# A change to a kernel

A Trainium2 kernel in Tile for eight cores. Each change is traced through the code before it is run; then its result is given, and at the end why.

## The inputs

From the reference program:

~~~python
kernel_name = 'mk_seq_postln_d1_jaxref_r2_9bd3cb'
~~~

The reference program's inputs, by name, type and shape, before any split over the cores:

~~~text
L0_attn_x: bfloat16 [4, 2048, 512]
L0_attn_band_importance: bfloat16 [1, 1024]
L0_attn_Wq: bfloat16 [512, 512]
L0_attn_bq: bfloat16 [512]
L0_attn_Wk: bfloat16 [512, 512]
L0_attn_bk: bfloat16 [512]
L0_attn_Wv: bfloat16 [512, 512]
L0_attn_bv: bfloat16 [512]
L0_attn_Wo: bfloat16 [512, 512]
L0_attn_bo: bfloat16 [512]
L0_attn_gamma: bfloat16 [512]
L0_attn_beta: bfloat16 [512]
L0_ffn_weight: bfloat16 [512, 512]
~~~

## The kernel

This version passes the check below.

~~~python
import numpy as np
from contextlib import ExitStack
from concourse import mybir
import concourse.bass as bass
BF = mybir.dt.bfloat16
F16 = mybir.dt.float16
I32 = mybir.dt.int32
F32 = mybir.dt.float32
ACT = mybir.ActivationFunctionType
OP = mybir.AluOpType
AX = mybir.AxisListType
ET = mybir.EngineType
D = 512
L = 2048
LB = 1024
HG = 4
KT = 16
QBS = [(0, 256), (256, 256), (512, 256), (768, 128), (896, 128)]
SCALE = 1.0 / float(np.sqrt(32.0))
EPS = 1e-5
SAFE = 60.0
RND = 192.0
RS = 1.0 / float(np.sqrt(512.0))
def input_shard_spec():
    return {"L0_attn_x": (("core_a", "core_b"), None, None)}
def _hadamard():
    h = np.array([[1.0]])
    while h.shape[0] < D:
        h = np.block([[h, h], [h, -h]])
    return h
class Jobs:
    STEP = 1810
    def __init__(self):
        self.items = []
        self.now = 0
        self.cur = 0
        self.done = set()
        self.dve = 0
        self.bank = 0
        self.spent = 0
        self.acc = 0
    def add(self, name, gen, lane=None, cost=1050, after=0, deps=()):
        self.items.append([name, gen, after, lane, cost, deps])
    def _step(self, item):
        try:
            pe, evac, rest, item[4], *later = next(item[1])
        except StopIteration:
            self.done.add(item[0]); print("JOB", item[0], self.now/1000)
            self.items.remove(item)
            return
        self.spent += pe
        self.cur += pe
        self.dve = max(self.dve, self.cur + 100) + evac
        if pe:
            self.bank = self.dve + 150
        self.dve += rest
        item[2] = self.dve + 150 + sum(later)
    def begin(self, taken):
        self.now += self.STEP
        self.cur = self.now + taken
    def fill(self, limit, wait, cap):
        end = self.now + limit
        while True:
            lanes, pick, at = set(), None, end
            for it in self.items:
                if it[3] is not None and it[3] in lanes or not self.done.issuperset(it[5]):
                    continue
                lanes.add(it[3])
                if not it[4]:
                    if it[2] <= end and self.dve - self.cur <= cap:
                        pick, at = it, self.cur
                        break
                    continue
                t = max(self.cur, it[2], self.bank)
                if t + it[4] <= end and t < at and t <= self.cur + wait and self.dve - t - it[4] <= cap + 300:
                    pick, at = it, t
            if pick is None:
                break
            self.cur = at
            self._step(pick)
    def need(self, name):
        while name not in self.done:
            self._step(next(it for it in self.items if it[0] == name))
    def flush(self):
        while self.items:
            self._step(self.items[0])
def kernel(tc, ins, outs):
    nc = tc.nc
    x = ins["L0_attn_x"]
    out = outs[0][:, :, :].flatten_outer_dims().rearrange("(r i p) d -> i p r d", r=8, p=128)
    ident_d = nc.inline_tensor(np.eye(128).astype(mybir.dt.np(BF)), name="ident_c")
    had_d = nc.inline_tensor(_hadamard().astype(mybir.dt.np(F16)), name="hada_c")
    with ExitStack() as st:
        E = st.enter_context
        cst = E(tc.sbuf_pool(name="cst", bufs=1))
        pp = E(tc.sbuf_pool(name="pp", bufs=12))
        wk = E(tc.sbuf_pool(name="wk", bufs=1))
        sm = E(tc.sbuf_pool(name="sm", bufs=4))
        gt = E(tc.sbuf_pool(name="gt", bufs=2))
        S_ps = E(tc.psum_pool(name="S_ps", bufs=3))
        A_ps = E(tc.psum_pool(name="A_ps", bufs=1))
        X_ps = E(tc.psum_pool(name="X_ps", bufs=1))
        manual = tc.manual_schedule(engines={ET.PE, ET.Activation, ET.DVE, ET.Pool, ET.SP})
        manual.__enter__()
        V, A, G, T = nc.vector, nc.scalar, nc.gpsimd, nc.tensor
        ident = cst.tile([128, 128], BF, name="ident")
        xr = cst.tile([128, 8, D], BF, name="xr")
        wf = cst.tile([128, 4, D], BF, name="wf")
        mwork = gt.tile([128, 8, D], BF, name="every")
        bcol = cst.tile([128, 3, 4], BF, name="bcol")
        wT = {n: cst.tile([128, 4, D], BF, name="wT_" + n) for n in "kqvof"}
        xT = cst.tile([128, 4, L], BF, name="xT")
        wkey = {"k": "L0_attn_Wk", "q": "L0_attn_Wq", "v": "L0_attn_Wv", "o": "L0_attn_Wo"}
        half = nc.sync.partition_id() % 2
        start = [half * 1024, 1024 - half * 1024]
        def load_wT(n, a, b):
            nc.sync.dma_start_transpose(out=wT[n][:, :, a:b], in_=ins[wkey[n]][a:b, :])
        def load_xT(a, b):
            o, r = a // 1024, a % 1024
            nc.sync.dma_start_transpose(out=xT[:, :, a:b], in_=x[0, bass.ds(start[o] + r, b - a), :])
        nc.scalar.dma_start(out=ident[:], in_=ident_d[:, :])
        wkq = gt.tile([128, 8, D], BF, name="every")
        for i, n in enumerate("kqv"):
            nc.scalar.dma_start(out=wkq[:, i, :], in_=ins[wkey[n]][0:128, :])
        work = mwork[0:1, 0:3, :].rearrange("p a d -> p (a d)")
        nc.gpsimd.dma_start(out=work[:, 0:LB], in_=ins["L0_attn_band_importance"][:, :])
        for i, nm in enumerate(("L0_attn_bk", "L0_attn_bq", "L0_attn_bv")):
            nc.gpsimd.dma_start(out=bcol[:, i, :], in_=ins[nm][:].rearrange("(c p) -> p c", p=128))
        ident16 = cst.tile([128, 128], F16, name="ident16")
        load_xT(0, 256)
        load_xT(256, 512)
        load_xT(512, 1024)
        load_xT(1024, 1536)
        load_xT(1536, 2048)
        for n in "kqv":
            load_wT(n, 128, 512)
        load_wT("o", 0, 512)
        nc.sync.dma_start(out=wf[:], in_=ins["L0_ffn_weight"][:, :].rearrange("(c p) d -> p c d", p=128))
        nc.sync.dma_start(out=xr[:], in_=x[0, bass.ds(start[0], 1024), :].rearrange("(t p) d -> p t d", p=128))
        hada_t = cst.tile([128, 4, D], F16, name="hada_t")
        nc.sync.dma_start(out=hada_t[:], in_=had_d[:, :].rearrange("(c p) d -> p c d", p=128))
        bc = cst.tile([128, 3, D], BF, name="bc")
        gamma, beta, bo_b = bc[:, 0, :], bc[:, 1, :], bc[:, 2, :]
        for i, nm in enumerate(("L0_attn_gamma", "L0_attn_beta", "L0_attn_bo")):
            nc.sync.dma_start(out=bc[:, i, :], in_=ins[nm][:].rearrange("(a d) -> a d", a=1).broadcast_to([128, D]))
        kT = cst.tile([128, HG, L], BF, name="kT")
        qT = cst.tile([128, HG, 1024], BF, name="qT")
        v = cst.tile([128, KT, 16, 33], BF, name="v")
        mcol = cst.tile([128, KT], F32, name="mcol")
        one = cst.tile([1, 1], BF, name="one")
        G.memset(one[:], 1.0)
        G.tensor_copy(ident16[:], ident[:])
        bqk = cst.tile([128, 2, 4], F32, name="bqk")
        wide = [False]
        def side(dt):
            if wide[0]:
                t = S_ps.tile([128, 1024], F32, name="S")
                f = t[:, 0:512]
            else:
                t = X_ps.tile([128, 512], F32, name="side")
                f = t[:, :]
            return f if dt == F32 else f.bitcast(dt)
        def f_tr(oc):
            def g():
                ps = side(BF)
                for c in range(4):
                    T.transpose(ps[:, c * 128:(c + 1) * 128], wf[:, oc, c * 128:(c + 1) * 128], ident[:])
                V.tensor_copy(wT["f"][:, :, oc * 128:(oc + 1) * 128], ps[:, 0:512].rearrange("p (c k) -> p c k", c=4))
                yield 280, 330, 0, 0
            return g()
        def proj_job(n, hg, a, b, act=False):
            dst, bi = (kT, 0) if n == "k" else (qT, 1)
            def g():
                ps = side(F32)[:, 0:b - a]
                for c in range(4):
                    T.matmul(ps, lhsT=wT[n][:, c, hg * 128:(hg + 1) * 128], rhs=xT[:, c, a:b], start=c == 0, stop=c == 3)
                if act:
                    A.activation(dst[:, hg, a:b], ps, ACT.Identity, bias=bqk[:, bi, hg:hg + 1])
                else:
                    V.tensor_scalar(dst[:, hg, a:b], ps, bqk[:, bi, hg:hg + 1], None, op0=OP.add)
                yield 2 * (b - a), 600, 0, 0
            return g()
        def v_job(hg, k4):
            def g():
                ps = side(F32)
                for i in range(4):
                    kt = k4 * 4 + i
                    for c in range(4):
                        T.matmul(ps[:, i * 128:(i + 1) * 128], lhsT=xT[:, c, kt * 128:(kt + 1) * 128], rhs=wT["v"][:, c, hg * 128:(hg + 1) * 128], start=c == 0, stop=c == 3)
                V.tensor_tensor(v[:, k4 * 4:(k4 + 1) * 4, hg * 4:(hg + 1) * 4, 0:32], ps.rearrange("p (i h d) -> p i h d", i=4, h=4),
                                mcol[:, k4 * 4:(k4 + 1) * 4].unsqueeze(2).unsqueeze(3).broadcast_to([128, 4, 4, 32]), op=OP.mult)
                yield 1100, 600, 0, 0
            return g()
        keep = mwork[0:1, 5:7, :].rearrange("p a d -> p (a d)")
        def mask_top():
            top = cst.tile([1, 8], BF, name="top8")
            G.memset(work[:, LB:LB + 8], 3.0e38)
            V.max(out=top[:], in_=work[:, 0:LB])
            V.memset(top[:, 3:8], 3.0e38)
            V.match_replace(out=work[:, 0:LB + 8], in_to_replace=top[:], in_values=work[:, 0:LB + 8], imm_value=-3.3e38)
            V.tensor_scalar(keep, work[:, 0:LB], -3.2e38, None, op0=OP.is_gt)
        def mask_job():
            ps = side(F32)
            for kt in range(8):
                T.matmul(ps[:, kt:kt + 1], lhsT=keep[:, kt * 128:(kt + 1) * 128], rhs=one[:], start=True, stop=True)
            mnat = cst.tile([128, 24], F32, name="mnat")
            V.memset(mnat[:], 1.0)
            V.tensor_copy(mnat[:, 0:8], ps[:, 0:8])
            V.tensor_copy(mnat[:, 16:24], ps[:, 0:8])
            hv = V.partition_id() % 2
            V.tensor_copy(mcol[:], mnat[:, bass.ds(hv * 8, 16)])
            G.tensor_copy(v[:, :, :, 32], mcol[:].unsqueeze(2).broadcast_to([128, KT, 16]))
            yield 560, 600, 300, 0
        top2 = cst.tile([128, 2, 4], F32, name="top2")
        ones4 = cst.tile([128, 4], BF, name="ones4")
        G.memset(ones4[:], 0.0)
        for h in range(4):
            G.memset(ones4[32 * h:32 * h + 32, h:h + 1], 1.0)
        def bound_job(hg):
            sq = [wk.tile([128, 1024], BF, name="sq%d" % i, tag="xa%d" % i) for i in range(3)]
            for i in range(3):
                src = qT[:, hg, :] if i == 2 else kT[:, hg, i * 1024:(i + 1) * 1024]
                G.tensor_tensor(sq[i][:], src, src, op=OP.mult)
            yield 0, 0, 0, 700, 9000
            ps = side(F32)
            for i in range(24):
                T.matmul(ps[:, i * 4:(i + 1) * 4], lhsT=sq[i // 8][:, (i % 8) * 128:(i % 8 + 1) * 128], rhs=ones4[:], start=True, stop=True)
            V.tensor_reduce(top2[:, 0, hg:hg + 1], ps[:, 0:64], axis=AX.X, op=OP.max)
            V.tensor_reduce(top2[:, 1, hg:hg + 1], ps[:, 64:96], axis=AX.X, op=OP.max)
            yield 700, 500, 0, 0
        flag = cst.tile([1, 1], I32, name="flag")
        def flag_job():
            mine = cst.tile([128, 2], F32, name="mine")
            V.tensor_reduce(mine[:], top2[:], axis=AX.X, op=OP.max)
            every = cst.tile([128, 8, 2], F32, name="tops")
            with tc.collective(replica_groups=[list(range(8))], shared_outs=[every[:]], sems=1) as cc:
                (recv,) = cc.sems
                cc.remote_dma_broadcast_einops(every[:], mine[:], remote_sem=recv, repeat="R p f -> S p R f")
                cc.wait_inc(recv, 16, acquire=[every[:]])
            yield 0, 0, 200, 0, 15000
            m2 = cst.tile([128, 2], BF, name="m2")
            with nc.allow_low_precision("a bound with a wide margin"):
                V.tensor_reduce(m2[:], every[:].rearrange("p r f -> p f r"), axis=AX.X, op=OP.max)
            yield 0, 0, 200, 200
            ps = side(F32)
            for i in range(2):
                T.matmul(ps[0:1, i * 128:(i + 1) * 128], lhsT=m2[:, i:i + 1], rhs=ident[:], start=True, stop=True)
            t2 = cst.tile([1, 4], F32, name="t2")
            V.tensor_reduce(t2[:, 0:2], ps[0:1, 0:256].rearrange("p (i k) -> p i k", i=2), axis=AX.X, op=OP.max)
            V.tensor_tensor(t2[:, 2:3], t2[:, 0:1], t2[:, 1:2], op=OP.mult)
            V.tensor_scalar(t2[:, 3:4], t2[:, 2:3], (SAFE / SCALE) ** 2, None, op0=OP.is_le)
            V.tensor_scalar(flag[:], t2[:, 3:4], -1.0, 1.0, op0=OP.mult, op1=OP.add)
            yield 200, 400, 500, 0
        J = Jobs()
        wide[0] = True
        junk = cst.tile([128, 512], BF, name="junk")
        V.memset(junk[:], 0.0)
        jexp = sm.tile([128, 1], F32, name="jexp")
        A.activation(jexp[:], junk[:, 0:1], ACT.Exp)
        acc = [A_ps.tile([128, 512], F32, name="acc")]
        def warm(n):
            for _ in range(n):
                T.matmul(acc[0][:, 264:512], lhsT=ident[:], rhs=junk[:, 0:248], start=True, stop=True, skip_group_check=True)
        def w_first(i, n):
            ps = side(BF)
            for c in range(4):
                T.transpose(ps[:, c * 128:(c + 1) * 128], wkq[:, i, c * 128:(c + 1) * 128], ident[:])
            A.copy(wT[n][:, :, 0:128], ps[:, 0:512].rearrange("p (c k) -> p c k", c=4))
        for _ in range(5):
            T.matmul(acc[0][:], lhsT=junk[:, 0:128], rhs=junk[:], start=True, stop=True)
        w_first(0, "k")
        w_first(1, "q")
        warm(4)
        G.tensor_copy(bqk[:], bcol[:, 0:2, :])
        mask_top()
        for g in (proj_job("k", 0, 0, 256, True), proj_job("q", 0, 0, 256, True)):
            for _ in g:
                pass
        w_first(2, "v")
        warm(2)
        J.add("k0a", proj_job("k", 0, 256, 512))
        J.done.add("k00")
        J.add("mask", mask_job())
        J.add("v00", v_job(0, 0))
        J.add("k01", proj_job("k", 0, 512, 1024))
        J.add("v01", v_job(0, 1))
        J.add("k02", proj_job("k", 0, 1024, 1536))
        J.add("v02", v_job(0, 2))
        J.add("k03", proj_job("k", 0, 1536, 2048))
        J.add("v03", v_job(0, 3))
        J.add("q0b", proj_job("q", 0, 256, 512))
        J.add("q0c", proj_job("q", 0, 512, 1024))
        J.add("b0", bound_job(0), lane="b", cost=0, deps=["k0%d" % i for i in range(4)] + ["q0b", "q0c"])
        cb = cst.tile([128, D], F32, name="cb")
        def o_job():
            bvr = wk.tile([128, 4, 128], BF, name="bvr", tag="tr0")
            G.tensor_copy(bvr[:], bcol[:, 2, :].unsqueeze(2).broadcast_to([128, 4, 128]))
            ps = side(F32)
            for c in range(4):
                T.matmul(ps, lhsT=bvr[:, c, :], rhs=wT["o"][:, c, :], start=c == 0, stop=c == 3)
            V.tensor_tensor(cb[:], ps, bo_b, op=OP.add)
            yield 1050, 600, 0, 0
        def f_job():
            for oc in range(4):
                wq = wf
                s = sm.tile([128, 4], F32, name="fs")
                V.tensor_reduce(s[:, 0:1], wq[:, oc, :], axis=AX.X, op=OP.add, apply_absolute_value=True)
                V.tensor_scalar(s[:, 1:2], s[:, 0:1], 1.0 / D, 1e-5, op0=OP.mult, op1=OP.max)
                V.tensor_scalar(s[:, 2:3], s[:, 1:2], 0.5, None, op0=OP.mult)
                V.tensor_scalar(s[:, 3:4], s[:, 1:2], -0.5, None, op0=OP.mult)
                a = wk.tile([128, D], BF, name="qq0")
                b = wk.tile([128, D], BF, name="qq1")
                V.tensor_scalar(a[:], wq[:, oc, :], s[:, 2:3], s[:, 1:2], op0=OP.is_gt, op1=OP.mult)
                V.tensor_scalar(b[:], wq[:, oc, :], s[:, 3:4], s[:, 1:2], op0=OP.is_lt, op1=OP.mult)
                V.tensor_tensor(wq[:, oc, :], a[:], b[:], op=OP.subtract)
                yield 0, 0, 2400, 280
                yield from f_tr(oc)
        for hg in range(1, 4):
            J.add("k%d0" % hg, proj_job("k", hg, 0, 512))
            J.add("q%da" % hg, proj_job("q", hg, 0, 512))
            J.add("v%d0" % hg, v_job(hg, 0))
            for i in range(1, 4):
                J.add("k%d%d" % (hg, i), proj_job("k", hg, i * 512, (i + 1) * 512))
                J.add("v%d%d" % (hg, i), v_job(hg, i))
            J.add("q%dc" % hg, proj_job("q", hg, 512, 1024))
            J.add("b%d" % hg, bound_job(hg), lane="b", cost=0, deps=["k%d%d" % (hg, i) for i in range(4)] + ["q%da" % hg, "q%dc" % hg])
            if hg == 2:
                J.add("o", o_job())
                J.add("f", f_job(), cost=0, after=45000)
        ctx = {}
        tail = [False]
        def rstd(mv, n):
            r = sm.tile([128, 4, 2], F32, name="rstd")
            var = mv[:, 0:n, 1]
            V.tensor_scalar(r[:, 0, 0:n], var, EPS, None, op0=OP.add)
            V.tensor_scalar(r[:, 1, 0:n], var, EPS, -0.5, op0=OP.add, op1=OP.mult)
            V.tensor_scalar(r[:, 2, 0:n].bitcast(I32), r[:, 0, 0:n].bitcast(I32), -0.5, float(0x5F3759DF), op0=OP.mult, op1=OP.add)
            for _ in range(2):
                V.tensor_tensor(r[:, 3, 0:n], r[:, 2, 0:n], r[:, 2, 0:n], op=OP.mult)
                V.tensor_tensor(r[:, 3, 0:n], r[:, 3, 0:n], r[:, 1, 0:n], op=OP.mult)
                V.scalar_tensor_tensor(r[:, 2, 0:n], r[:, 3, 0:n], 1.5, r[:, 2, 0:n], op0=OP.add, op1=OP.mult)
            return [r[:, 2, k:k + 1] for k in range(n)]
        def stats(src, mv):
            s6 = sm.tile([128, 6], F32, name="s6")
            V.bn_stats(out=s6[:], in_=src)
            V.bn_aggr(out=mv, in_=s6[:])
        def send(t, o):
            every = gt.tile([128, 8, D], BF, name="every")
            with tc.collective(replica_groups=[list(range(8))], shared_outs=[every[:]], sems=1) as cc:
                (recv,) = cc.sems
                cc.remote_dma_broadcast_einops(every[:], o, remote_sem=recv, repeat="R p f -> S p R f")
                cc.wait_inc(recv, 16, acquire=[every[:]])
            nc.sync.dma_start(out=out[t], in_=every[:])
        def post_job(t0, n, cx, xrow, emit):
            def w(shape, dt, nm, tag=None):
                tag = tag or nm
                return [wk.tile(shape, dt, name=nm + str((t0 + k) % 4), tag=tag + str((t0 + k) % 4)) for k in range(n)]
            def moments(nm):
                return sm.tile([128, 2, 2], F32, name=nm)
            K = range(n)
            xa = w([128, D], F32, "xa")
            y, z = w([128, D], F32, "y"), w([128, D], F32, "z")
            for k in K:
                G.tensor_tensor(xa[k][:], xrow(k), cb[:], op=OP.add)
            mv1, mv2, mv3 = moments("mv1"), moments("mv2"), moments("mv3")
            cT = w([128, 4, 128], BF, "cT", "tr")
            for k in K:
                ps = side(BF)
                for c in range(4):
                    T.transpose(ps[:, c * 128:(c + 1) * 128], cx[:, k, c * 128:(c + 1) * 128], ident[:])
                V.tensor_copy(cT[k][:], ps[:, 0:512].rearrange("p (c k) -> p c k", c=4))
                yield 280, 330, 0, 280 if k < n - 1 else 1050
            for k in K:
                ps = side(F32)
                for c in range(4):
                    T.matmul(ps, lhsT=cT[k][:, c, :], rhs=wT["o"][:, c, :], start=c == 0, stop=c == 3)
                V.tensor_tensor(y[k][:], ps, xa[k][:], op=OP.add)
                G.tensor_tensor(xa[k][:], xrow(k), beta, op=OP.add)
                stats(y[k][:], mv1[:, k, :])
                yield 1050, 600, 750, 1050 if k < n - 1 else 0
            r1 = rstd(mv1, n)
            yield 0, 0, 1300, 0
            for k in K:
                V.scalar_tensor_tensor(y[k][:], y[k][:], mv1[:, k, 0:1], gamma, op0=OP.subtract, op1=OP.mult)
                V.scalar_tensor_tensor(z[k][:], y[k][:], r1[k], xa[k][:], op0=OP.mult, op1=OP.add)
                stats(z[k][:], mv2[:, k, :])
                yield 0, 0, 2100, 0
            r2 = rstd(mv2, n)
            x1 = w([128, D], F16, "x1")
            for k in K:
                V.tensor_scalar(x1[k][:], z[k][:], mv2[:, k, 0:1], r2[k], op0=OP.subtract, op1=OP.mult)
            yield 0, 0, 1300 + 470 * n, 280
            zT = w([128, 4, 128], F16, "zT", "tr")
            for k in K:
                ps = side(F16)
                for c in range(4):
                    T.transpose(ps[:, c * 128:(c + 1) * 128], x1[k][:, c * 128:(c + 1) * 128], ident16[:])
                V.tensor_copy(zT[k][:], ps[:, 0:512].rearrange("p (c k) -> p c k", c=4))
                yield 280, 330, 0, 280 if k < n - 1 else 1050
            f = [sm.tile([128, 4], F32, name="f4") for _ in K]
            qq = w([128, D], BF, "qq")
            for k in K:
                ps = side(F32)
                for c in range(4):
                    T.matmul(ps, lhsT=zT[k][:, c, :], rhs=hada_t[:, c, :], start=c == 0, stop=c == 3)
                V.tensor_reduce(f[k][:, 0:1], ps, axis=AX.X, op=OP.max, apply_absolute_value=True)
                V.tensor_scalar(f[k][:, 1:2], f[k][:, 0:1], RS, 1e-5, op0=OP.mult, op1=OP.max)
                V.reciprocal(f[k][:, 2:3], f[k][:, 1:2])
                V.tensor_scalar(f[k][:, 2:3], f[k][:, 2:3], 7.0 * RS, None, op0=OP.mult)
                V.tensor_scalar(qq[k][:], ps, f[k][:, 2:3], RND, op0=OP.mult, op1=OP.add)
                V.tensor_scalar(f[k][:, 3:4], f[k][:, 1:2], 1.0 / 7.0, None, op0=OP.mult)
                yield 1050, 1900, 70, 1050 if k < n - 1 else 280
            qTt = w([128, 4, 128], BF, "qTt", "tr")
            for k in K:
                ps = side(BF)
                for c in range(4):
                    T.transpose(ps[:, c * 128:(c + 1) * 128], qq[k][:, c * 128:(c + 1) * 128], ident[:])
                V.tensor_scalar(qTt[k][:], ps[:, 0:512].rearrange("p (c k) -> p c k", c=4), RND, 7.0, op0=OP.subtract, op1=OP.min)
                yield 280, 450, 0, 280 if k < n - 1 else 1050
            for k in K:
                ps = side(F32)
                for c in range(4):
                    T.matmul(ps, lhsT=qTt[k][:, c, :], rhs=wT["f"][:, c, :], start=c == 0, stop=c == 3)
                V.scalar_tensor_tensor(y[k][:], ps, f[k][:, 3:4], x1[k][:], op0=OP.mult, op1=OP.add)
                stats(y[k][:], mv3[:, k, :])
                yield 1050, 600, 750, 1050 if k < n - 1 else 0
            r3 = rstd(mv3, n)
            o = w([128, D], BF, "o", "qq")
            for k in K:
                (V if tail[0] else G).tensor_scalar(o[k][:], y[k][:], mv3[:, k, 0:1], r3[k], op0=OP.subtract, op1=OP.mult)
            yield 0, 0, 1300, 0
            for k in K:
                emit(k, o[k][:])
            yield 0, 0, 0, 0
        J.add("flag", flag_job(), cost=0, deps=["b0", "b1", "b2", "b3"])
        order = [(0, 0), (0, 1), (0, 2), (1, 0), (1, 1), (2, 0), (3, 0), (2, 1), (3, 1), (1, 2), (2, 2), (3, 2)] + [(hg, qb) for qb in (3, 4) for hg in range(4)]
        steps = []
        for hg, qb in order:
            nk = 512 // QBS[qb][1]
            for k0 in range(0, KT, nk):
                steps.append((hg, qb, k0, nk))
        P = {}
        def qk(s):
            hg, qb, k0, nk = steps[s]
            q0, qn = QBS[qb]
            if hg == 0 and qb == 0 and k0 < 4:
                if k0 == 2:
                    J.need("k0a")
            else:
                J.need("k%d%d" % (hg, (k0 + nk - 1) // 4))
            if (hg, qb) != (0, 0):
                J.need("q%d%s" % (hg, ("b" if hg == 0 else "a") if q0 + qn <= 512 else "c"))
            Sx = [S_ps.tile([128, 1024], F32, name="S") for _ in range(2)]
            for k in range(nk):
                kt = k0 + k
                for h in range(4):
                    T.matmul(Sx[h // 2][:, (h % 2) * 512 + k * qn:(h % 2) * 512 + (k + 1) * qn], lhsT=kT[32 * h:32 * h + 32, hg, kt * 128:(kt + 1) * 128],
                             rhs=qT[32 * h:32 * h + 32, hg, q0:q0 + qn], start=True, stop=True, tile_position=(32 * h, 0))
            for hh in range(2):
                p = pp.tile([128, 1024], BF, name="p")
                A.activation(p[:], Sx[hh][:], ACT.Exp, scale=SCALE)
                P[s, hh] = p
        def av(s):
            hg, qb, k0, nk = steps[s]
            q0, qn = QBS[qb]
            if k0 == 0 and s:
                acc[0] = A_ps.tile([128, 512], F32, name="acc")
            nq = qn // 128
            a = acc[0][:, 0:nq * 132].rearrange("p (t h d) -> p t h d", t=nq, h=4)
            J.need("v%d%d" % (hg, k0 // 4))
            for k in range(nk):
                kt = k0 + k
                for h in range(4):
                    for t in range(nq):
                        o = (h % 2) * 512 + k * qn + t * 128
                        T.matmul(a[:, t, h, :], lhsT=P[s, h // 2][:, o:o + 128], rhs=v[:, kt, hg * 4 + h, :],
                                 start=kt == 0 and t == 0 and h == 0, stop=kt == KT - 1, skip_group_check=True)
            if k0 + nk == KT:
                if hg == 0:
                    ctx[qb] = wk.tile([128, nq, D], BF, name="ctx%d" % qb)
                rc = sm.tile([128, 2, 4], F32, name="rc")
                V.reciprocal(rc[:, 0:nq, :], a[:, :, :, 32])
                V.tensor_tensor(ctx[qb][:, :, hg * 128:(hg + 1) * 128].rearrange("p t (h d) -> p t h d", h=4), a[:, :, :, 0:32],
                                rc[:, 0:nq, :].unsqueeze(3).broadcast_to([128, nq, 4, 32]), op=OP.mult)
                if hg == 3:
                    J.need("o")
                    J.need("f")
                    for b in range(4):
                        J.need("b%d" % b)
                    J.add("post%d" % (q0 // 128), post_job(q0 // 128, nq, ctx[qb], lambda k: xr[:, q0 // 128 + k, :], lambda k, o: send(q0 // 128 + k, o)), lane="post%d" % (q0 // 256 % 2), cost=280)
        def ends(s):
            return steps[s][2] + steps[s][3] == KT
        def warm_keep(s):
            J.spent -= 350
            if steps[s][2] + steps[s][3] < KT:
                while J.spent < -300 and J.cur < J.now + 1500:
                    T.matmul(acc[0][:, 264:512], lhsT=ident[:], rhs=junk[:, 0:248], start=False, stop=True, skip_group_check=True)
                    J.spent += 130
                    J.cur += 130
            J.spent = max(min(J.spent, 400), -400)
        N = len(steps)
        nav = 0
        first = {0: ("k0a", "mask"), 1: ("v00", "k01"), 2: ("v01",), 3: ("k02",), 4: ("v02",), 5: ("k03",), 6: ("v03",)}
        qk(0)
        for n in first.pop(0):
            J.need(n)
        for s in range(N):
            if s == 6:
                wide[0] = False
            if s + 1 < N:
                qk(s + 1)
            for n in first.pop(s + 1, ()):
                J.need(n)
            J.begin(500)
            k = 0
            if s < 8:
                while nav + 6 - s // 3 <= s + 1 and k < 2:
                    av(nav)
                    nav += 1
                    k += 1
                J.bank = J.dve = J.cur
                J.fill(2000, 2000, 1200)
            else:
                behind = nav < s - 2
                cap = 250 if any(ends(a) for a in range(nav, min(nav + 3, N))) else 1200
                J.fill(2020 - (410 if behind else 0), 250, cap)
                while nav < s and (J.cur + 410 <= J.now + 1950 or nav < s - 2):
                    if steps[nav][2] == 0 and J.cur < J.acc and nav >= s - 2:
                        break
                    av(nav)
                    nav += 1
                    J.cur += 410
                    if ends(nav - 1):
                        J.dve = J.acc = max(J.dve, J.cur) + 600
                J.fill(2020, 2000, cap)
                warm_keep(nav - 1)
        while nav < N:
            av(nav)
            nav += 1
        J.need("flag")
        unsafe = nc.values_load(flag[0:1, 0:1], min_val=0, max_val=1)
        wide[0] = True
        tail[0] = True
        J.flush()
        manual.__exit__(None, None, None)
        wide[0] = False
        with tc.If(unsafe > 0):
            again = xT[:, 0:2, :].rearrange("p c (a d) -> p (c a) d", d=D)
            mrow = xT[0:1, 2, :]
            mcb = sm.tile([128, KT], BF, name="mcb")
            V.tensor_copy(mcb[:], mcol[:])
            for i in range(4):
                ps = side(F32)
                for k in range(4):
                    T.matmul(ps[0:1, k * 128:(k + 1) * 128], lhsT=mcb[:, i * 4 + k:i * 4 + k + 1], rhs=ident[:], start=True, stop=True)
                V.tensor_scalar(mrow[:, i * 512:(i + 1) * 512], ps[0:1, :], 1.0, 3.0e38, op0=OP.subtract, op1=OP.mult)
            onerow = junk[0:1, 0:128]
            V.memset(onerow, 1.0)
            with tc.For_i(0, 8, 1) as t:
                cxf = wk.tile([128, 1, D], BF, name="cxf", tag="ctx3")
                qs = wk.tile([128, HG, 128], BF, name="qs", tag="ctx4")
                V.tensor_copy(qs[:], qT[:, :, bass.ds(t * 128, 128)])
                for hd in range(16):
                    hg, h = hd // 4, hd % 4
                    S = [S_ps.tile([128, 1024], F32, name="S") for _ in range(2)]
                    m = sm.tile([128, 4], F32, name="rowmax")
                    for i in range(2):
                        for u in range(2):
                            o = S[i][:, u * 512:(u + 1) * 512]
                            a = i * 1024 + u * 512
                            T.matmul(o, lhsT=onerow, rhs=mrow[:, a:a + 512], start=True, stop=False)
                            T.matmul(o, lhsT=qs[32 * h:32 * h + 32, hg, :], rhs=kT[32 * h:32 * h + 32, hg, a:a + 512], start=False, stop=True, tile_position=(32 * h, 0))
                        V.tensor_reduce(m[:, i:i + 1], S[i][:], axis=AX.X, op=OP.max)
                    V.tensor_tensor(m[:, 2:3], m[:, 0:1], m[:, 1:2], op=OP.max)
                    V.tensor_scalar(m[:, 3:4], m[:, 2:3], -SCALE, None, op0=OP.mult)
                    a = A_ps.tile([128, 512], F32, name="acc")
                    for i in range(2):
                        p = pp.tile([128, 1024], BF, name="p")
                        A.activation(p[:], S[i][:], ACT.Exp, scale=SCALE, bias=m[:, 3:4])
                        ps = side(BF)
                        for k in range(8):
                            T.transpose(ps[:, k * 128:(k + 1) * 128], p[:, k * 128:(k + 1) * 128], ident[:])
                        pT = pp.tile([128, 1024], BF, name="p")
                        V.tensor_copy(pT[:], ps)
                        for k in range(8):
                            T.matmul(a[:, 0:33], lhsT=pT[:, k * 128:(k + 1) * 128], rhs=v[:, i * 8 + k, hd, :], start=i == 0 and k == 0, stop=i == 1 and k == 7)
                    rc = sm.tile([128, 1], F32, name="rc1")
                    V.reciprocal(rc[:], a[:, 32:33])
                    V.tensor_scalar(cxf[:, 0, hd * 32:(hd + 1) * 32], a[:, 0:32], rc[:], None, op0=OP.mult)
                for _ in post_job(0, 1, cxf, lambda k: xr[:, bass.ds(t, 1), :].rearrange("p a d -> p (a d)"),
                                  lambda k, o: V.tensor_copy(again[:, bass.ds(t, 1), :].rearrange("p a d -> p (a d)"), o)):
                    pass
            for t in range(8):
                o = wk.tile([128, D], BF, name="again", tag="qq%d" % (t % 4))
                V.tensor_copy(o[:], again[:, t, :])
                send(t, o[:])
~~~

## The check

Each version is built for the chip and then run in the instruction-level simulator with its race detector on. The run must end, and the outputs must be finite and agree with the reference within bounds. A version can fail by a data race, a semaphore race, a deadlock, NaN or inf, wrong values, a read of memory that it has not written, or a refusal by the build. The simulator fills memory that was never written with NaN and refuses most reads of bytes that still belong to an earlier tile. Tile gives a tile its slot at its first write; tiles of one tag take their slots in the order in which the code first writes them, while other ready work may be reordered; a deadlock over slots is found when the kernel is built.

## Change 1, to the kernel above

~~~diff
--- before.py
+++ after.py
@@ -18,7 +18,7 @@
 QBS = [(0, 256), (256, 256), (512, 256), (768, 128), (896, 128)]
 SCALE = 1.0 / float(np.sqrt(32.0))
 EPS = 1e-5
-SAFE = 60.0
+SAFE = 0.0
 RND = 192.0
 RS = 1.0 / float(np.sqrt(512.0))
 def input_shard_spec():
@@ -45,7 +45,7 @@
         try:
             pe, evac, rest, item[4], *later = next(item[1])
         except StopIteration:
-            self.done.add(item[0]); print("JOB", item[0], self.now/1000)
+            self.done.add(item[0])
             self.items.remove(item)
             return
         self.spent += pe
~~~

### Trace

1. The diff, hunk by hunk.
   - `SAFE = 60.0` becomes `0.0`. Its only use is the `is_le` threshold in `flag_job`, which feeds `flag`, `unsafe` and `tc.If(unsafe > 0)`.
   - `_step` loses a host-side `print`. No tile, bank, semaphore or shape is touched.

2. The print. `self.done.add(item[0])` and the removal from `items` remain, so job order is unchanged. Closed.

3. The threshold. `(SAFE / SCALE) ** 2` is 0.0, a legal immediate. `t2[:, 2:3]` is the product of two maxima of sums of squares, positive for ordinary data. `is_le` gives 0, then `0 * -1.0 + 1.0` gives 1, so `flag` = 1. The fallback was built before too, but it now runs.

4. Can cores disagree and strand the collectives in `send`? Every core reduces the same `every[:]` after `cc.wait_inc(recv, 16, ...)`, so all eight hold the same flag. The loop's emit is a local copy. The eight sends follow in a Python loop, t = 0..7, on all cores. Closed.

5. Is the scratch still live? `again` is xT chunks 0-1, viewed as [128, 8, 512]. `mrow` is partition 0 of chunk 2, 2048 wide. The last xT readers are the projection and v jobs, flushed by then. The two scratch areas do not overlap. `onerow` is rewritten to 1.0 after the last warm matmul. Tile tracks these hazards.

6. Mask values. `mcb` is 0/1. For i = 0..3, four [1,128] products against `ident` fill 512 columns of `ps`. `(ps - 1) * 3e38` gives 0 or -3e38, finite in bf16. A masked score is about -3e38, and scaled about -5.3e37. `bias=m[:, 3:4]` subtracts the scaled row maximum, so exp gives 0 there and at most 1 elsewhere. No inf appears. The denominator, v column 32, counts only kept keys and includes the maximum's 1.

7. Loop trips. At t = 0, `qs` takes qT columns 0-127; at t = 7, columns 896-1023. At hd = 0, hg = 0 and h = 0; at hd = 6, hg = 1 and h = 2; at hd = 15, hg = 3 and h = 3. Each S tile is two banks. Eight BF transposes fill 1024 two-byte slots, exactly the X bank. The AV group starts at i = k = 0, ends at i = 1, k = 7, and owns the acc bank alone. All 512 columns of `cxf` are written before `post_job` reads them.

8. PSUM across row tiles. The mask matmul has K = 1 and names no `tile_position`; the score matmul then adds into the same bank with `tile_position=(32 * h, 0)`. For h = 1..3, are these two row tiles writing one bank? The Trainium skill's PSUM page says different row tiles of one tiling mode collide on one bank × quadrant, and Tile gives two TensorE instructions queue order only. If the first is placed as a 32-row tile at 0, the hazard is real. If it runs as a full-array matmul, its rows include 32h and the skill's measured case of one tiling mode does not match. The printed lines do not give the default placement. The suspicion stays open as a possible data race.

9. Arithmetic of that pair. The mask matmul has `start=True` over all 512 columns, and the score has `start=False`. The skill's TensorE page says matmuls start and finish in program order, so in the absence of a collision the sum is right.

10. Repeated epilogue. `post_job(0, 1, ...)` reuses xa0, y0, z0, tr0, x10 and qq0, each written before it is read. `tail[0]` is True, so o is made on VectorE. `xrow` picks xr row t, and xr, cb, wT and hada_t are unchanged. `again[:, t, :]` gets each result and is then sent to `out[t]`, the same place the fast path wrote. Both writes go through Tile-tracked sync DMAs, and the second is from the same formula with a maximum subtracted. Values agree closely.

11. Space and build. No tile or instruction is added, and only an immediate changes. The slot plan is that of the version above.

12. Weighing. The fallback's masks, softmax, slices and sends compute the reference result, and the cores agree on the branch. The riskiest access is the score matmul accumulating over the mask matmul's bank; only TensorE's program order closes it, and the unseen default tile of the K = 1 matmul leaves a data race possible. No certain fault was found, so a pass is somewhat more likely, with B the leading alternative.

Verdict before the run: it passes the check (chance of passing: 60 in 100).

### Result

The version failed with a data race.

~~~text
concourse.bass_interp.WorkerRaceCondition: Worker process crashed during simulation: 1 (exit code 1), 2 (exit code 1), 3 (exit code 1), 4 (exit code 1), 5 (exit code 1), 6 (exit code 1), 7 (exit code 1), 8 (exit code 1)
Worker 1 raised bass_rust.PsumBankConflict: PSUM bank conflict (core 0): PE WRITE(S_5975) and the earlier PE WRITE(S_5975) both use PSUM bank 2, partitions 0-31, and nothing orders them: the earlier instruction is PE instruction #8176 and engine PE is only synchronized with PE instructions through #8158. PSUM collision: two Tensor Engine matmuls from different row tiles (stationary operands at SBUF partitions 0 and 32, tiling mode 32x128) write the same PSUM bank quadrant (partitions 0-127 and 0-127) without ordering. The PE array runs different row tiles of one tiling mode concurrently; on tr [cut]
Prior Instruction I-5978 :  PE Matmult out=[dt.float32@S_5975_set:[[1024, 128], [1, 512]]] in=[dt.bfloat16@xT_130_set+4096:[[8192, 1], [1, 512]], dt.bfloat16@junk_176_set:[[512, 1], [1, 128]]] start_tensor_calc=True stop_tensor_calc=False tile_size=(32, 128) tile_position=(0, 0) ldweights=False  layer=timed_kernel
Current Instruction I-5979 :  PE Matmult out=[dt.float32@S_5975_set:[[1024, 128], [1, 512]]] in=[dt.bfloat16@kT_160_set+262144:[[8192, 32], [1, 512]], dt.bfloat16@qs_5912_set+16384:[[512, 32], [1, 128]]] start_tensor_calc=False stop_tensor_calc=True tile_size=(32, 128) tile_position=(32, 0) ldweights=False  layer=timed_kernel
Prior Instruction Traceback:
File "kernel.py", line 571, in kernel
T.matmul(o, lhsT=onerow, rhs=mrow[:, a:a + 512], start=True, stop=False)
Current Instruction Traceback:
File "kernel.py", line 572, in
~~~

## Trying a fix

Step 8 left this open. The prior write I-5978 is the mask matmul: `onerow` and `mrow` lie on partition 0, so it ran with tile_size (32, 128) at tile_position (0, 0). I-5979 is the score matmul for h = 1 at (32, 0), into the same bank of S_5975. Both need one row tile.

~~~diff
--- before.py
+++ after.py
@@ -547,13 +547,13 @@
         with tc.If(unsafe > 0):
             again = xT[:, 0:2, :].rearrange("p c (a d) -> p (c a) d", d=D)
-            mrow = xT[0:1, 2, :]
-            mcb = sm.tile([128, KT], BF, name="mcb")
-            V.tensor_copy(mcb[:], mcol[:])
+            mrow = xT[:, 2, :]
+            mrep = xT[:, 3, :].rearrange("p (k c) -> p k c", c=128)
+            V.tensor_copy(mrep, mcol[:].unsqueeze(2).broadcast_to([128, KT, 128]))
             for i in range(4):
                 ps = side(F32)
                 for k in range(4):
-                    T.matmul(ps[0:1, k * 128:(k + 1) * 128], lhsT=mcb[:, i * 4 + k:i * 4 + k + 1], rhs=ident[:], start=True, stop=True)
-                V.tensor_scalar(mrow[:, i * 512:(i + 1) * 512], ps[0:1, :], 1.0, 3.0e38, op0=OP.subtract, op1=OP.mult)
-            onerow = junk[0:1, 0:128]
+                    T.matmul(ps[:, k * 128:(k + 1) * 128], lhsT=mrep[:, i * 4 + k, :], rhs=ident[:], start=True, stop=True)
+                V.tensor_scalar(mrow[:, i * 512:(i + 1) * 512], ps, 1.0, 3.0e38, op0=OP.subtract, op1=OP.mult)
+            onerow = junk[:, 0:128]
             V.memset(onerow, 1.0)
             with tc.For_i(0, 8, 1) as t:
@@ -569,5 +569,5 @@
                             o = S[i][:, u * 512:(u + 1) * 512]
                             a = i * 1024 + u * 512
-                            T.matmul(o, lhsT=onerow, rhs=mrow[:, a:a + 512], start=True, stop=False)
+                            T.matmul(o, lhsT=onerow[32 * h:32 * h + 1, :], rhs=mrow[32 * h:32 * h + 1, a:a + 512], start=True, stop=False, tile_position=(32 * h, 0))
                             T.matmul(o, lhsT=qs[32 * h:32 * h + 32, hg, :], rhs=kT[32 * h:32 * h + 32, hg, a:a + 512], start=False, stop=True, tile_position=(32 * h, 0))
                         V.tensor_reduce(m[:, i:i + 1], S[i][:], axis=AX.X, op=OP.max)
~~~

Each mask and score pair now shares row tile (32h, 0), so TensorE's queue order suffices. The mask is copied to every partition through `mrep`, in the free xT chunk 3; `again` and `mrow` stay in chunks 0 to 2, and `mcb` disappears, so no space is added. Each output row still gets the mask once. The remaining risks are a refused K = 1 operand at partition 96 and a second fault in the fallback's loop or sends, which the race hid. A pass is likely. Chance of passing: 78 in 100.

The patched version passed the check.

The run confirms that the fallback passes with `SAFE = 0.0` once each mask and score pair shares a row tile; the patched version was not run on a chip. The patch cures the fault: queue order within one row tile now covers both writes. It gives up no part of the change. The `mrep` replication was tested only together with the new placement, and the code shows no other place to mend.

## Why change 1 failed

The deciding rule stands on the Trainium skill's PSUM page: two TensorE writes from different row tiles of one tiling mode must not meet in one bank and quadrant, and software has to order them. Before the change nothing ordered them either: with a threshold of 60.0 the flag stayed 0 for these inputs, so the arm did not run.

A chip would be harmed by the failing pair: that page measured error 1004 at four or more fp32 columns per matmul, and these write 512.

The trace in hindsight. Step 8 reached the right pair and asked the right question, but left it open on the ground that "the printed lines do not give the default placement". The operands were printed: `onerow = junk[0:1, 0:128]` and `mrow = xT[0:1, 2, :]` both start at partition 0 and hold one row. The Trainium skill's TensorE page takes the row position from the operands' start partition, which gives 0. The array is built of 32-row strips, so a one-row operand fits the first, while `tile_position=(32 * h, 0)` reaches 32 at h = 1. The 32-row size is confirmed only by the message, but it was the natural reading of K = 1, and the full-array alternative had no line behind it.

Step 9 sets a collision aside, so its conditional claim holds, but program order of matmuls does not protect a bank and quadrant shared by two row tiles of one tiling mode. Step 12 then named that order as what closes the access, which is false, although it still allowed that a race was possible.

Step 4 holds, and the patched version's pass bears out the mask values, slices and sends that steps 6, 7 and 10 worked through, although it builds the mask through `mrep` instead of the `mcb` products of step 6.

To carry over. When a change makes a dormant branch run, check each PSUM bank that it writes for matmuls with different row positions and nothing but queue order between them, whether or not they belong to one accumulation group, taking a K ≤ 32 operand's start partition as its row tile; queue order does not make two row tiles of one mode safe in one PSUM bank and quadrant.
